# Attention output projection moved from fp32 to split float32r matmuls, with split operands kept in FFN scratch

A Trainium2 kernel in raw Bass, reviewed for correctness before it was run.

## The reference

~~~python
import numpy as np
import jax
import jax.numpy as jnp
def _softmax(x, axis=-1):
    return jax.nn.softmax(x, axis=axis)
def _gelu(x):
    return jax.nn.gelu(x, approximate=True)
def _silu(x):
    return jax.nn.silu(x)
def _sigmoid(x):
    return jax.nn.sigmoid(x)
def _layernorm(x, axis=-1, eps=1e-05):
    m = jnp.mean(x, axis=axis, keepdims=True)
    v = jnp.var(x, axis=axis, keepdims=True)
    return (x - m) / jnp.sqrt(v + eps)
def _scatter_add(tgt, idx, src, axis=0):
    return tgt.at[idx].add(src)
def _segment_sum(src, seg, n):
    return jax.ops.segment_sum(src, seg, n)
kernel_name = 'mk_xattn_ffn_d1_seqx_r8_de2672'
def setup_inputs(seed: int=0):
    np.random.seed(seed)
    _w = jnp.asarray
    def _rec_inputs():
        import jax
        import jax.numpy as jnp
        _rk = jax.random.key(seed)
        x = 7.22e-05 + 1 * jax.random.normal(jax.random.fold_in(_rk, 1), (32, 64, 256), jnp.float32)
        _lenS = 64 - jax.random.randint(jax.random.fold_in(_rk, 7), (32,), 0, max(1, 64 // 4) + 1, jnp.int32)
        _lenS2 = 64 - jax.random.randint(jax.random.fold_in(_rk, 8), (32,), 0, max(1, 64 // 4) + 1, jnp.int32)
        _ctx_1024P = jax.random.normal(jax.random.fold_in(_rk, 11), (32, 16, 128), jnp.float32)
        _ctx_1024c = jax.random.dirichlet(jax.random.fold_in(_rk, 511), 0.3 * jnp.ones((16,), jnp.float32), (32, 64))
        _ctx_1024t = jnp.einsum('bsk,bkd->bsd', _ctx_1024c, _ctx_1024P)
        _ctx_1024t = _ctx_1024t * jax.lax.rsqrt(jnp.mean(jnp.square(_ctx_1024t)) + 1e-12) * 0.953939
        ctx_1024 = -1.39393e-06 + 0.999914 * (_ctx_1024t + 0.3 * jax.random.normal(jax.random.fold_in(_rk, 611), (32, 64, 128), jnp.float32))
        fside_BxSx2_0 = jax.random.uniform(jax.random.fold_in(_rk, 12), (32, 64, 2), jnp.float32, 0.0, 0.999707)
        return (x, ctx_1024, fside_BxSx2_0)
    x, ctx_1024, fside_BxSx2_0 = _rec_inputs()
    def _L0_xattn_setup():
        import jax, jax.numpy as jnp
        import numpy as np
        DIM = 256
        CTX_DIM = 128
        N_HEADS = 32
        HEAD_DIM = DIM // N_HEADS
        POS_DIM = 2
        B, N, CTXN = (2, 256, 256)
        ROPE_BASE = 10000.0
        def apply_axial_rope(x, pos):
            b, n, h, d = x.shape
            p = pos.shape[-1]
            dpa = d // p
            half = dpa // 2
            freqs = ROPE_BASE ** (-jnp.arange(half, dtype=x.dtype) / half)
            ang = pos[..., :, None] * freqs
            cos = jnp.cos(ang)[:, :, None, :, :]
            sin = jnp.sin(ang)[:, :, None, :, :]
            xr = x.reshape(b, n, h, p, half, 2)
            x1, x2 = (xr[..., 0], xr[..., 1])
            out = jnp.stack([x1 * cos - x2 * sin, x1 * sin + x2 * cos], axis=-1)
            return out.reshape(b, n, h, d)
        key = jax.random.key(seed)
        ks = jax.random.split(key, 8)
        x = jax.random.normal(ks[0], (B, N, DIM), jnp.float32)
        ctx = jax.random.normal(ks[1], (B, CTXN, CTX_DIM), jnp.float32)
        pos_map = jax.random.uniform(ks[2], (B, N, POS_DIM), jnp.float32)
        ctx_pos_map = jax.random.uniform(ks[3], (B, CTXN, POS_DIM), jnp.float32)
        Wq = jax.random.normal(ks[4], (DIM, DIM), jnp.float32) / np.sqrt(DIM)
        Wkv = jax.random.normal(ks[5], (CTX_DIM, 2 * DIM), jnp.float32) / np.sqrt(CTX_DIM)
        Wout = jax.random.normal(ks[6], (DIM, DIM), jnp.float32) / np.sqrt(DIM)
        bout = jnp.zeros((DIM,), jnp.float32)
        return {'x': x, 'ctx': ctx, 'pos_map': pos_map, 'ctx_pos_map': ctx_pos_map, 'Wq': Wq, 'Wkv': Wkv, 'Wout': Wout, 'bout': bout}
    _L0_xattn_all = _L0_xattn_setup()
    _L0_xattn_in = {k: v for k, v in _L0_xattn_all.items() if k in ('Wq', 'Wkv', 'Wout', 'bout')}
    del _L0_xattn_all
    def _L0_ffn_setup():
        import jax, jax.numpy as jnp
        import numpy as np
        LN_EPS = 1e-05
        L2_EPS = 1e-12
        def _l2norm(v, axis):
            n = jnp.sqrt(jnp.sum(v * v, axis=axis, keepdims=True))
            return v / jnp.maximum(n, L2_EPS)
        key = jax.random.key(seed)
        ks = jax.random.split(key, 4)
        B, N, D, E, S, H = (8, 256, 256, 16, 128, 64)
        x = jax.random.normal(ks[0], (B, N, D), dtype=jnp.float32)
        mu = jax.random.normal(ks[1], (D, E, S), dtype=jnp.float32) / np.sqrt(D)
        W1 = jax.random.normal(ks[2], (E, D, H), dtype=jnp.float32) * np.sqrt(2.0 / D)
        W2 = jax.random.normal(ks[3], (E, H, D), dtype=jnp.float32) * np.sqrt(2.0 / (H + D))
        return {'x': x, 'gamma': jnp.ones((D,), jnp.float32), 'beta': jnp.zeros((D,), jnp.float32), 'mu': mu, 'scale': jnp.ones((1,), jnp.float32), 'W1': W1, 'b1': jnp.zeros((E, H), jnp.float32), 'W2': W2, 'b2': jnp.zeros((E, D), jnp.float32)}
    _L0_ffn_all = _L0_ffn_setup()
    _L0_ffn_in = {k: v for k, v in _L0_ffn_all.items() if k in ('gamma', 'beta', 'mu', 'scale', 'W1', 'b1', 'W2', 'b2')}
    del _L0_ffn_all
    return {'x': x, 'ctx_1024': ctx_1024, 'fside_BxSx2_0': fside_BxSx2_0, 'L0_xattn_Wq': _L0_xattn_in['Wq'], 'L0_xattn_Wkv': _L0_xattn_in['Wkv'], 'L0_xattn_Wout': _L0_xattn_in['Wout'], 'L0_xattn_bout': _L0_xattn_in['bout'], 'L0_ffn_gamma': _L0_ffn_in['gamma'], 'L0_ffn_beta': _L0_ffn_in['beta'], 'L0_ffn_mu': _L0_ffn_in['mu'], 'L0_ffn_scale': _L0_ffn_in['scale'], 'L0_ffn_W1': _L0_ffn_in['W1'], 'L0_ffn_b1': _L0_ffn_in['b1'], 'L0_ffn_W2': _L0_ffn_in['W2'], 'L0_ffn_b2': _L0_ffn_in['b2']}
def reference(x, ctx_1024, fside_BxSx2_0, L0_xattn_Wq, L0_xattn_Wkv, L0_xattn_Wout, L0_xattn_bout, L0_ffn_gamma, L0_ffn_beta, L0_ffn_mu, L0_ffn_scale, L0_ffn_W1, L0_ffn_b1, L0_ffn_W2, L0_ffn_b2):
    import jax
    import jax.numpy as jnp
    def _L0_xattn_ref(x, ctx, pos_map, ctx_pos_map, Wq, Wkv, Wout, bout):
        import jax, jax.numpy as jnp
        import numpy as np
        DIM = 256
        CTX_DIM = 128
        N_HEADS = 32
        HEAD_DIM = DIM // N_HEADS
        POS_DIM = 2
        B, N, CTXN = (2, 256, 256)
        ROPE_BASE = 10000.0
        def apply_axial_rope(x, pos):
            b, n, h, d = x.shape
            p = pos.shape[-1]
            dpa = d // p
            half = dpa // 2
            freqs = ROPE_BASE ** (-jnp.arange(half, dtype=x.dtype) / half)
            ang = pos[..., :, None] * freqs
            cos = jnp.cos(ang)[:, :, None, :, :]
            sin = jnp.sin(ang)[:, :, None, :, :]
            xr = x.reshape(b, n, h, p, half, 2)
            x1, x2 = (xr[..., 0], xr[..., 1])
            out = jnp.stack([x1 * cos - x2 * sin, x1 * sin + x2 * cos], axis=-1)
            return out.reshape(b, n, h, d)
        b, n, _ = x.shape
        ctx_n = ctx.shape[1]
        q = (x @ Wq).reshape(b, n, N_HEADS, HEAD_DIM)
        k, v = jnp.split(ctx @ Wkv, 2, axis=-1)
        k = k.reshape(b, ctx_n, N_HEADS, HEAD_DIM)
        v = v.reshape(b, ctx_n, N_HEADS, HEAD_DIM)
        q = apply_axial_rope(q, pos_map)
        k = apply_axial_rope(k, ctx_pos_map)
        scale = 1.0 / np.sqrt(HEAD_DIM).astype(np.float32)
        logits = jnp.einsum('bqhd,bkhd->bhqk', q, k) * scale
        w = jax.nn.softmax(logits, axis=-1)
        attn = jnp.einsum('bhqk,bkhd->bqhd', w, v)
        attn = attn.reshape(b, n, N_HEADS * HEAD_DIM)
        return attn @ Wout + bout
    def _L0_ffn_ref(x, gamma, beta, mu, scale, W1, b1, W2, b2):
        import jax, jax.numpy as jnp
        import numpy as np
        LN_EPS = 1e-05
        L2_EPS = 1e-12
        def _l2norm(v, axis):
            n = jnp.sqrt(jnp.sum(v * v, axis=axis, keepdims=True))
            return v / jnp.maximum(n, L2_EPS)
        B, N, D = x.shape
        _, E, S = mu.shape
        mean = jnp.mean(x, axis=-1, keepdims=True)
        var = jnp.mean(jnp.square(x - mean), axis=-1, keepdims=True)
        x_ln = (x - mean) / jnp.sqrt(var + LN_EPS) * gamma + beta
        x_n = _l2norm(x_ln, -1) * scale
        mu_n = _l2norm(mu, 0)
        logits = jnp.einsum('bnd,des->bnes', x_n, mu_n)
        dispatch = jax.nn.softmax(logits, axis=1)
        combine = jax.nn.softmax(logits.reshape(B, N, E * S), axis=-1)
        slot_in = jnp.einsum('bnd,bnes->besd', x_ln, dispatch)
        h = jax.nn.gelu(jnp.einsum('besd,edh->besh', slot_in, W1) + b1[None, :, None, :], approximate=False)
        slot_out = jnp.einsum('besh,ehd->besd', h, W2) + b2[None, :, None, :]
        out = jnp.einsum('bsd,bns->bnd', slot_out.reshape(B, E * S, D), combine)
        return out
    x = x + _L0_xattn_ref(_layernorm(x, axis=-1), ctx_1024, fside_BxSx2_0, fside_BxSx2_0, L0_xattn_Wq, L0_xattn_Wkv, L0_xattn_Wout, L0_xattn_bout)
    x = x + _L0_ffn_ref(_layernorm(x, axis=-1), L0_ffn_gamma, L0_ffn_beta, L0_ffn_mu, L0_ffn_scale, L0_ffn_W1, L0_ffn_b1, L0_ffn_W2, L0_ffn_b2)
    return x
_drawn_inputs = setup_inputs
def setup_inputs(seed=0):
    import zlib
    import numpy as np
    out = dict(_drawn_inputs(seed))
    spreads = {'L0_xattn_bout': (0.0, 0.1),
     'L0_ffn_gamma': (1.0, 0.6),
     'L0_ffn_beta': (0.0, 0.675),
     'L0_ffn_b1': (0.0, 0.8),
     'L0_ffn_b2': (0.0, 0.367)}
    factors = {'L0_ffn_mu': 8.0}
    for name, (base, spread) in spreads.items():
        noise = np.random.default_rng([zlib.crc32(name.encode()), seed]).standard_normal(out[name].shape)
        drawn = base * np.exp(spread * noise) if base else spread * noise
        out[name] = jnp.asarray(drawn.astype(out[name].dtype))
    for name, factor in factors.items():
        out[name] = (out[name] * factor).astype(out[name].dtype)
    return out
~~~

## The kernel before

This version passed the check below.

Parts that the change does not touch are left out, as marked.

~~~python
import concourse.bass as bass
from concourse import mybir
from contextlib import ExitStack
F32 = mybir.dt.float32
F32R = mybir.dt.float32r
ALU = mybir.AluOpType
ACT = mybir.ActivationFunctionType
AX = mybir.AxisListType
P = 128
BATCH, SEQ, DIM, CDIM = 32, 64, 256, 128
TILES = BATCH * SEQ // P
KD = DIM // P
HEADS, HD = 32, 8
EXPERTS, SLOTS, HID = 16, 128, 64
ES = EXPERTS * SLOTS
AHEAD = 4
BANK = 512
LN_EPS = 1e-5
L2_EPS = 1e-12
ROPE_FREQ = (1.0, 0.01)
SAFE = 80.0
GROUPS = 4
HC = HID + 1
VC = HD + 1
VBUF = 3
NQ = 4
LATE = 5
FIRST = 2
SUMS = 3
SPREAD = 8
# ... lines 31 to 34 left out
def build(nc, x, ctx_in, pos, Wq, Wkv, Wout, bout, gamma, beta, mu, scale, W1, b1, W2, b2, out):
    ctx = ExitStack()
    with ctx:
        def sb(name, *shape, dt=F32):
            return ctx.enter_context(nc.sbuf_tensor(name, list(shape), dt))
        def split(name, *shape):
            return sb(name + "_h", *shape, dt=F32R), sb(name + "_l", *shape, dt=F32R)
        def sem(name):
            return ctx.enter_context(nc.semaphore(name))
        ident = sb("ident", P, P)
        ones = sb("ones", P, P)
        wqkv = split("wqkv", P, KD + 2, DIM)
        wo = sb("wo", P, KD, DIM)
        mu_raw = sb("mu_raw", P, KD, ES)
        mun = split("mun", P, KD, ES)
        w12_raw = sb("w12_raw", P, 2, ES)
        w1 = split("w1", P, KD, EXPERTS * HID)
        w2 = split("w2", P, EXPERTS // 2, DIM)
        mu_r = sb("mu_r", P, 5, EXPERTS)
        b2s = sb("b2s", 96, DIM)
        b2w = sb("b2w", 96, DIM, dt=F32R)
        boutb = sb("boutb", P, DIM)
        scaleb = sb("scaleb", P, 1)
# ... lines 58 to 68 left out
        xa = sb("xa", P, TILES, DIM)
        ctile = sb("ctile", P, 8, CDIM)
        st1 = sb("st1", P, TILES, 6)
        ln1 = sb("ln1", P, 8, TILES)
        xl = sb("xl", P, 2, DIM)
        xn = sb("xn", P, 2, DIM)
        xT = split("xT", P, 2, 3, P)
        ra = sb("ra", P, 64, 8)
        rb = sb("rb", P, 64, 8)
        qkr = sb("qkr", P, 2, DIM)
        qT = sb("qT", P, 2, P)
        kT = sb("kT", P, 2, 4, P)
        vw = sb("vw", P, VBUF, 2, HEADS // 2, 2 * VC)
        mx = sb("mx", P, GROUPS, 8)
        pb = sb("pb", P, 2, GROUPS, 8, SEQ)
        pT = sb("pT", P, 16, P)
        rc = sb("rc", P, HEADS)
        on = sb("on", P, DIM)
        oT = sb("oT", P, DIM)
        st2 = sb("st2", P, TILES, 6)
        ln2 = sb("ln2", P, 8, TILES)
        ss = sb("ss", P, 2)
        sm2 = sb("sm2", P, 2, 8)
        rn = sb("rn", P, 2)
        xlT = split("xlT", P, KD, P)
        eb = sb("eb", P, EXPERTS, SLOTS)
        es = sb("es", P, EXPERTS)
        es3 = sb("es3", P, 96)
        rs = sb("rs", P, 2, 2)
        rh = sb("rh", P, EXPERTS, 2)
        gT = split("gT", P, EXPERTS // 2, P)
        esT = sb("esT", 96, P, dt=F32R)
        quad = ctx.enter_context(nc.psum_tensor("quad", [P, 4 * BANK], F32))
        bank = [quad[:, i * BANK:(i + 1) * BANK] for i in range(4)]
        bank += [ctx.enter_context(nc.psum_tensor(f"bank{i}", [P, BANK], F32)) for i in range(4, 8)]
        x_loaded = [sem("x_loaded0"), sem("x_loaded1"), sem("x_loaded2")]
        wqkv_loaded = sem("wqkv_loaded")
        small_loaded = sem("small_loaded")
        wo_loaded = sem("wo_loaded")
        pos_loaded = sem("pos_loaded")
        mu_loaded = sem("mu_loaded")
# ... lines 110 to 151 left out
        k_filled = sem("k_filled")
        k1_filled = sem("k1_filled")
        q_ready = sem("q_ready")
        k0_ready = sem("k0_ready")
        k1_ready = sem("k1_ready")
        hmask_step = sem("hmask_step")
        warmed = sem("warmed")
        s_filled = sem("s_filled")
        max_done = sem("max_done")
        sub_done = sem("sub_done")
        p_ready = sem("p_ready")
        pT_filled = sem("pT_filled")
        pT_ready = sem("pT_ready")
        o_filled = sem("o_filled")
        rc_done = sem("rc_done")
        on_ready = sem("on_ready")
        onT_filled = sem("onT_filled")
        oT_ready = sem("oT_ready")
        a_filled = sem("a_filled")
        x1_ready = sem("x1_ready")
        st2_ready = sem("st2_ready")
        var_step = sem("var_step")
        var_ready = sem("var_ready")
        r2_step = sem("r2_step")
        r2_ready = sem("r2_ready")
        z_ready = sem("z_ready")
        aff_step = sem("aff_step")
        xl_ready = sem("xl_ready")
        ss_ready = sem("ss_ready")
        ss_clamped = sem("ss_clamped")
        rn_step = sem("rn_step")
        rn_ready = sem("rn_ready")
        xlT_filled = sem("xlT_filled")
        xlT_split = sem("xlT_split")
        xlT_ready = sem("xlT_ready")
        l_filled = sem("l_filled")
        e_ready = sem("e_ready")
# ... lines 189 to 212 left out
        stored = [sem("stored0"), sem("stored1")]
        x_d = x.rearrange("b s d -> (b s) d").rearrange("(t p) d -> p t d", p=P)
        ctx_d = ctx_in.rearrange("b s d -> (b s) d").rearrange("(t p) d -> p t d", p=P)
        pos_d = pos.rearrange("b s c -> (b s) c").rearrange("(t p) c -> p t c", p=P)
        out_d = out.rearrange("b s d -> (b s) d").rearrange("(t p) d -> p t d", p=P)
        def row(v, n):
            return v.rearrange("(a d) -> a d", a=1).broadcast_to([P, n])
        PER = BANK // (2 * HC)
        HG = [range(i, min(i + PER, EXPERTS)) for i in range(0, EXPERTS, PER)]
        GG = [(HG[i][0], HG[min(i + 1, len(HG) - 1)][-1] + 1) for i in range(0, len(HG), 2)]
        LB0 = (0, 1, 2, 5)
        HB = (4, 5, 0, 1, 2, 3)
        GB = (6, 4)
        NT = 16
        def flat(t):
            return (t if isinstance(t, bass.AP) else t[:]).rearrange("p a b -> p (a b)")
        wqkv_raw = flat(pT)[:, 0:(KD + 2) * DIM].rearrange("p (k n) -> p k n", n=DIM)
        w1_raw, w2_raw = w12_raw[:, 0, :], w12_raw[:, 1, :]
        musq = [flat(eb), w12_raw[:, 0, :]]
        mu_rb = flat(eb)
        eblk = flat(pT).rearrange("p (m e j) -> p m e j", m=4, j=32)
        eT = mu_raw[:, 0, :].rearrange("p (a e j) -> p a e j", a=4, j=32)
        b1b = mu_raw[:, 1, 0:EXPERTS * HID].rearrange("p (e h) -> p e h", h=HID)
        gammab = mu_raw[:, 1, 1024:1024 + DIM]
        betab = mu_raw[:, 1, 1024 + DIM:1024 + 2 * DIM]
        w12f = flat(w12_raw)
        XW = EXPERTS * 2 * HC
        xw = w12f[:, 0:XW].rearrange("p (e c) -> p e c", c=2 * HC)
        yo = w12f[:, XW:XW + 2 * DIM].rearrange("p (a d) -> p a d", d=DIM)
        sq = w12f[:, XW + 2 * DIM:XW + 3 * DIM]
        hb = pb[:, 1].rearrange("p g h k -> p (g h k)").rearrange("p (e b h) -> p e b h", b=2, h=HID)
        block = ctx.enter_context(nc.Block())
        @block.sync
        def _(sp):
            def load_ctx(i, t0, t1):
                wait(sp, xT_filled, t1 - 8)
                sp.dma_start(ctile[:, t0 % 8:t0 % 8 + t1 - t0, :], ctx_d[:, t0:t1, :]).then_inc(ctx_loaded[i], 16)
# ... lines 250 to 263 left out
            sp.dma_start(xa[:, AHEAD:TILES, :], x_d[:, AHEAD:TILES, :]).then_inc(x_loaded[2], 16)
            for k in range(KD):
                sp.dma_start(w1_raw[:, k * 1024:(k + 1) * 1024].rearrange("p (e h) -> p e h", h=HID),
                             W1[:, k * P:(k + 1) * P, :].rearrange("e p h -> p e h")).then_inc(w12_loaded[k], 16)
# ... lines 268 to 270 left out
            sp.dma_start(scaleb[:], row(scale, 1)).then_inc(small_loaded, 16)
            sp.dma_start(wo[:], Wout.rearrange("(k p) n -> p k n", p=P)).then_inc(wo_loaded, 16)
            sp.dma_start(mu_raw[:], mu.rearrange("(k p) e s -> p k (e s)", p=P)).then_inc(mu_loaded, 16)
            load_ctx(2, 8, 12)
            load_ctx(3, 12, 16)
            sp.wait_ge(mu_ready, NQ * KD)
            sp.dma_start(b1b.rearrange("p e h -> p (e h)"), row(b1.rearrange("e h -> (e h)"), EXPERTS * HID))\
                .then_inc(wb_loaded, 16)
# ... lines 279 to 291 left out
        def _(pool):
# ... lines 293 to 321 left out
            def norm_x(t):
                wait(pool, xT_filled, t - 1)
                g.tensor_scalar(xn[:, t % 2, :], xa[:, t, :], ln1[:, 4, t].unsqueeze(1), ln1[:, 6, t].unsqueeze(1),
                                ALU.subtract, ALU.mult).then_inc(xn_ready, 1)
            def add_bout(t):
                g.tensor_tensor(xa[:, t, :], xa[:, t, :], boutb[:], ALU.add).then_inc(xb_ready, 1)
            def rope_sums(t):
# ... lines 329 to 338 left out
            def split_pool(raw, halves, base, done):
                high, low = halves
                g.tensor_copy(high, raw).then_inc(split_step, 1)
                pool.wait_ge(split_step, base + 1)
                g.tensor_tensor(low, raw, high.bitcast(F32), ALU.subtract).then_inc(done, 1)
            def split_w(j):
                raw, halves, c = (w1_raw, w1, j) if j < NQ else (w2_raw, w2, j - NQ)
                if j in (0, 2, 4):
                    pool.wait_ge(w12_loaded[j // 2], 16)
                cols = slice(c * BANK, (c + 1) * BANK)
                split_pool(raw[:, cols], [flat(h)[:, cols] for h in halves], j, w12_ready)
            def square_mu(c):
                if c == 0:
                    pool.wait_ge(mu_loaded, 16)
                cols = slice(c * BANK, (c + 1) * BANK)
                pool.wait_ge(w12_ready, c + 1)
                for k in range(KD):
                    g.tensor_tensor(musq[k][:, cols], mu_raw[:, k, cols], mu_raw[:, k, cols], ALU.mult)\
                        .then_inc(musq_ready, 1)
                pool.wait_ge(musq_ready, c * 3 + 2)
                g.tensor_tensor(musq[0][:, cols], musq[0][:, cols], musq[1][:, cols], ALU.add).then_inc(musq_ready, 1)
            def mu_norms():
                pool.wait_ge(muss_clamped, NQ)
                R = [mu_r[:, i, :] for i in range(5)]
# ... lines 363 to 369 left out
            def scale_mu(c, k):
                if k == 0:
                    pool.wait_ge(rb_ready, c + 1)
                cols, n = slice(c * BANK, (c + 1) * BANK), c * KD + k
                g.tensor_tensor(mu_raw[:, k, cols], mu_raw[:, k, cols], mu_rb[:, cols], ALU.mult)\
                    .then_inc(muscale_step, 1)
                pool.wait_ge(muscale_step, n + 1)
                split_pool(mu_raw[:, k, cols], [h[:, k, cols] for h in mun], 2 * NQ + n, mu_ready)
            def step(s, *work):
# ... lines 379 to 383 left out
                    pool.wait_ge(r1_ready, 4)
                if s + 3 < TILES:
                    norm_x(s + 3)
                    add_bout(s + 3)
                for what, at in work:
                    what(*at)
            pool.wait_ge(var1_ready, 1)
            deviations(ln1, 0, FIRST, r1_step, 0, r1_ready)
            pool.wait_ge(var1_ready, 2)
            deviations(ln1, FIRST, AHEAD, r1_step, 5, r1_ready)
            pool.wait_ge(r1_ready, 2)
            pool.wait_ge(xn_ready, 2)
            norm_x(2)
            split_w(0)
            pool.wait_ge(var1_ready, 3)
            deviations(ln1, AHEAD, 2 * AHEAD, r1_step, 10, r1_ready)
            pool.wait_ge(bout_loaded, 16)
            pool.wait_ge(r1_ready, 3)
            step(0, (add_bout, (0,)), (add_bout, (1,)), (add_bout, (2,)))
            step(1, (split_w, (1,)), (square_mu, (0,)))
            step(2, (split_w, (2,)), (square_mu, (1,)))
            step(3, (split_w, (3,)), (square_mu, (2,)))
            step(4, (square_mu, (3,)))
            step(5, (split_w, (4,)))
            step(6, (split_w, (5,)), (split_w, (6,)))
            step(7, (mu_norms, ()), (split_w, (7,)))
            for c in range(NQ):
                step(SPREAD + c, (scale_mu, (c, 0)), (scale_mu, (c, 1)))
            step(12, (clear_xw, ()))
            step(13)
            pool.wait_ge(var_ready, 1)
            deviations(ln2, 0, TILES - LATE, r2_step, 0, r2_ready)
            step(14)
            def affine(t, p):
                pool.wait_ge(z_ready, t + 1)
                g.tensor_tensor(xl[:, p, :], xl[:, p, :], gammab, ALU.mult).then_inc(aff_step, 1)
                pool.wait_ge(aff_step, t + 1)
# ... lines 421 to 440 left out
            pool.wait_ge(b2_split, 1)
            g.tensor_tensor(b2w[32:64, :], b2s[32:64, :], b2w[32:64, :].bitcast(F32), ALU.subtract).then_inc(b2_ready, 1)
            pool.wait_ge(b2_ready, 1)
            for t in range(2):
# ... lines 445 to 459 left out
        def _(act):
            a = nc.scalar
            act.dma_start(wqkv_raw[:, 0:KD, :], Wq.rearrange("(k p) n -> p k n", p=P)).then_inc(wqkv_loaded, 16)
            act.dma_start(wqkv_raw[:, KD:KD + 2, :], Wkv.rearrange("p (k n) -> p k n", k=2)).then_inc(wqkv_loaded, 16)
            act.wait_ge(wqkv_loaded, 32)
            a.copy(flat(wqkv[0]), flat(wqkv_raw)).then_inc(wqkv_step, 1)
            act.wait_ge(ang_ready, 1)
            a.activation(ang[:], ang[:], ACT.Sin).then_inc(sin_ready, 1)
# ... lines 468 to 471 left out
            def pT_copy(t, gr, b=None):
                b = 6 + gr % 2 if b is None else b
                act.wait_ge(pT_filled, t * 4 + gr + 1)
                if gr == 0:
                    wait(act, o_filled, t)
                a.copy(pT[:, 4 * gr:4 * gr + 4, :].rearrange("p a b -> p (a b)"), bank[b][:])\
                    .then_inc(pT_ready, 1)
            def v_copy(t):
                act.wait_ge(v_filled, t + 1)
                wait(act, o_filled, t - VBUF + 1)
                for b in range(2):
                    for j in range(2):
                        src = bank[6][64 * b:64 * b + 64, 0:DIM].rearrange(
                            "p (n j d) -> p n j d", j=2, d=HD)[:, :, j, :]
                        a.copy(vw[64 * j:64 * j + 64, t % VBUF, b, :, j * VC:j * VC + HD], src).then_inc(v_ready, 1)
            def q_copy(t):
                act.wait_ge(q_filled, t + 1)
                wait(act, s_filled, t * 4)
                a.copy(qT[:], bank[6][:, DIM:2 * DIM].rearrange("p (j n) -> p j n", j=2)).then_inc(q_ready, 1)
            def k1_copy(t):
                for j in range(4):
                    a.activation(kT[:, 1, j, :], bank[5][:, 3 * P:4 * P], ACT.Copy, scale=hmask[:, j:j + 1])\
                        .then_inc(k1_ready, 1)
            def oT_copy(t, b=5):
                act.wait_ge(onT_filled, t + 1)
                a.copy(oT[:], bank[b][:, 0:DIM]).then_inc(oT_ready, 1)
            def xT_high(t):
                act.wait_ge(xT_filled, t + 1)
                a.copy(flat(xT[0][:, t % 2]), bank[7][:, 0:3 * P]).then_inc(xT_split, 1)
            def rb_copy(c):
                act.wait_ge(rb_filled, c + 1)
                a.copy(mu_rb[:, c * BANK:(c + 1) * BANK], bank[6][:]).then_inc(rb_ready, 1)
            def first_step():
                exp_group(0, 0)
                exp_group(0, 1)
                pT_copy(0, 0)
                xT_high(2)
                v_copy(1)
                pT_copy(0, 1, 4)
                q_copy(1)
                k1_copy(1)
                exp_group(0, 2)
                exp_group(0, 3)
            def step(s, norms=None):
# ... lines 516 to 551 left out
            def xlT_high(t):
                act.wait_ge(xlT_filled, t + 1)
                a.copy(flat(xlT[0]), bank[6][:, 0:DIM]).then_inc(xlT_split, 1)
            def gelus(t):
                for i, (e0, e1) in enumerate(GG):
                    act.wait_ge(hn_ready, t * len(HG) + min(2 * i + 2, len(HG)))
                    a.activation(hb[:, e0:e1], hb[:, e0:e1], ACT.Gelu).then_inc(h_ready, 1)
            def esT_high(t, b=7):
                act.wait_ge(esT_filled, t + 1)
                a.copy(esT[:], bank[b][0:96, 0:P]).then_inc(esT_split, 1)
            def gT_high(t):
                for c in range(2):
                    act.wait_ge(g_filled, t * 2 + c + 1)
                    a.copy(gT[0][:, 4 * c:4 * c + 4, :].rearrange("p a b -> p (a b)"), bank[GB[c]][:])\
                        .then_inc(gT_split, 1)
            def ffn_step(s, p, last=False, sums=True):
# ... lines 568 to 605 left out
        def _(dve):
# ... lines 607 to 611 left out
            def moments(st, L, t0, t1, var_scale, var_bias, step, base, done):
                L = [L[:, i, t0:t1] for i in range(8)]
                st = [st[:, t0:t1, i] for i in range(6)]
                v.tensor_tensor(L[0], st[1], st[4], ALU.add).then_inc(step, 1)
                v.tensor_tensor(L[1], st[1], st[4], ALU.subtract).then_inc(step, 1)
                v.tensor_tensor(L[2], st[2], st[5], ALU.add).then_inc(step, 1)
                dve.wait_ge(step, base + 3)
# ... lines 619 to 633 left out
            PI = 3.141592653589793
            PI32 = 3.1415925
            TURN_HI, ROUND = 6.28125, 12582912.0
            TURN_LO = 2 * PI - TURN_HI
# ... lines 638 to 644 left out
            dve.wait_ge(ang_step, 4)
            v.tensor_scalar(turns[:], turns[:], ROUND, None, ALU.subtract).then_inc(ang_step, 1)
            dve.wait_ge(ang_step, 5)
            af, tf = (z[:].rearrange("p a t c f -> p (a t c f)") for z in (ang, turns))
# ... lines 649 to 655 left out
            def xT_low(t):
                dve.wait_ge(xT_split, t + 1)
                v.tensor_tensor(flat(xT[1][:, t % 2]), bank[7][:, 0:3 * P], flat(xT[0][:, t % 2]).bitcast(F32), ALU.subtract)\
                    .then_inc(xT_ready, 1)
            def rope_products(t):
# ... lines 661 to 670 left out
            def softmax_max(t, gr):
                dve.wait_ge(s_filled, t * 4 + gr + 2)
                v.reduce_max(mx[:, gr:gr + 2, :].rearrange("p g h -> p (g h)"),
                             quad[:, gr * BANK:(gr + 2) * BANK].rearrange("p (h k) -> p h k", k=SEQ), AX.X)\
                    .then_inc(max_done, 2)
            def softmax_sub(t, gr):
                dve.wait_ge(max_done, t * 4 + gr + 2)
                v.tensor_tensor(pb[:, t % 2, gr:gr + 2].rearrange("p g h k -> p (g h) k"),
                                quad[:, gr * BANK:(gr + 2) * BANK].rearrange("p (h k) -> p h k", k=SEQ),
                                mx[:, gr:gr + 2, :].rearrange("p g h -> p (g h)").unsqueeze(2)
                                .broadcast_to([P, 16, SEQ]), ALU.subtract).then_inc(sub_done, 2)
            def normalise(t):
                dve.wait_ge(o_filled, t + 1)
                o = bank[4][:, 0:HEADS * VC].rearrange("p (h c) -> p h c", c=VC)
                v.reciprocal(rc[:], o[:, :, HD]).then_inc(rc_done, 1)
                dve.wait_ge(rc_done, t + 1)
                v.tensor_tensor(on[:].rearrange("p (h d) -> p h d", d=HD), o[:, :, 0:HD],
                                rc[:].unsqueeze(2).broadcast_to([P, HEADS, HD]), ALU.mult).then_inc(on_ready, 1)
            def residual(t, b=5):
                dve.wait_ge(a_filled, t + 1)
                dve.wait_ge(xb_ready, t + 1)
                v.tensor_tensor(xa[:, t, :], bank[b][:, 0:DIM], xa[:, t, :], ALU.add).then_inc(x1_ready, 1)
            def stats(t):
                dve.wait_ge(x1_ready, t + 1)
                v.bn_stats(st2[:, t, :], xa[:, t, :]).then_inc(st2_ready, 1)
            def mu_clamp(q):
                dve.wait_ge(muss_ready, q + 1)
                v.tensor_scalar(mu_r[:, 0, 4 * q:4 * q + 4], bank[7][:, 3 * P:3 * P + 4], L2_EPS * L2_EPS, None, ALU.max)\
                    .then_inc(muss_clamped, 1)
            def first_step():
                softmax_max(0, 0)
                softmax_sub(0, 0)
                rope_products(1)
                softmax_max(0, 2)
                xT_low(2)
                softmax_sub(0, 2)
                k_copy(1)
            def step(s, norms=None):
# ... lines 709 to 712 left out
                if s + 1 == TILES:
                    xlT_copy(0)
                    clamp(0, 0)
                if s >= 2:
                    residual(s - 2)
                if s + 2 < TILES:
                    xT_low(s + 2)
                if norms is not None:
                    mu_clamp(norms)
                softmax_max(s, 2)
                if s + 1 == TILES:
                    softmax_sub(s, 2)
                if s + 1 < TILES:
                    k_copy(s + 1)
                if s >= 1:
                    normalise(s - 1)
                if s + 1 < TILES:
                    softmax_sub(s, 2)
                if s <= 4:
                    stats1(2 * AHEAD + 2 * (s - 1), 2 * AHEAD + 2 * s)
                if s == 4:
                    dve.wait_ge(st1_ready, TILES)
                    moments(st1, ln1, 2 * AHEAD, TILES, 1.0, LN_EPS, var1_step, 21, var1_ready)
                if s >= 2:
                    stats(s - 2)
            def center(t, p):
                wait(dve, xlT_filled, t - 1)
                v.tensor_scalar(xl[:, p, :], xa[:, t, :], ln2[:, 4, t].unsqueeze(1), ln2[:, 6, t].unsqueeze(1),
                                ALU.subtract, ALU.mult).then_inc(z_ready, 1)
            def clamp(t, p):
                dve.wait_ge(ss_ready, t + 1)
                wait(dve, rn_ready, t - 1)
                v.tensor_scalar(sm2[:, p, 0:1], ss[:, p:p + 1], L2_EPS * L2_EPS, None, ALU.max)\
                    .then_inc(ss_clamped, 1)
            def xlT_copy(t):
                dve.wait_ge(xlT_split, t + 1)
                v.tensor_tensor(flat(xlT[1]), bank[6][:, 0:DIM], flat(xlT[0]).bitcast(F32), ALU.subtract)\
                    .then_inc(xlT_ready, 1)
            def norm_x(t):
                v.tensor_scalar(xn[:, t, :], xa[:, t, :], ln1[:, 4, t].unsqueeze(1), ln1[:, 6, t].unsqueeze(1),
                                ALU.subtract, ALU.mult).then_inc(xn_ready, 1)
            def rope_sums(t):
                dve.wait_ge(ropeab_done, t * 2 + 2)
# ... lines 756 to 766 left out
            dve.wait_ge(wqkv_step, 1)
            v.tensor_tensor(flat(wqkv[1]), flat(wqkv_raw), flat(wqkv[0]).bitcast(F32), ALU.subtract)\
                .then_inc(wqkv_ready, 1)
            xT_low(0)
# ... lines 771 to 847 left out
            def esT_low(t, b=7):
                dve.wait_ge(esT_split, t + 1)
                v.tensor_tensor(esT[64:96, :], bank[b][64:96, 0:P], esT[64:96, :].bitcast(F32),
                                ALU.subtract).then_inc(esT_ready, 1)
            def gT_low(t, c):
                high, low = (h[:, 4 * c:4 * c + 4, :].rearrange("p a b -> p (a b)") for h in gT)
                dve.wait_ge(gT_split, t * 2 + c + 1)
                v.tensor_tensor(low, bank[GB[c]][:], high.bitcast(F32), ALU.subtract).then_inc(gT_ready, 1)
            def finish(t, p):
                dve.wait_ge(y_filled, t + 1)
                dve.wait_ge(rs_step, t * 2 + 2)
                wait(dve, stored[p], (t - p) * 8)
                v.scalar_tensor_tensor(out=yo[:, p, :], in0=bank[7][:, 0:DIM], scalar=rs[:, p, 1:2], in1=xa[:, t, :],
                                       op0=ALU.mult, op1=ALU.add).then_inc(yo_ready, 1)
            def ffn_step(s, p, last=False, ahead=True, first=False):
                if not first:
                    finish(s - 1, 1 - p)
                if not last:
# ... lines 866 to 880 left out
                for c in range(4):
                    turn_e(s + 1, c)
                    if ahead:
                        sum_e(s + 1, c)
                if not ahead:
                    sum_e(s + 1, 0)
                gT_low(s, 0)
                esT_low(s)
                gT_low(s, 1)
                if ahead:
                    row_sum(s + 1, 1 - p)
                xw_copy(s + 1, 0)
                xw_copy(s + 1, 1)
            sum_e(0, 0)
            residual(TILES - 2)
            sum_e(0, 1)
            sum_e(0, 2)
            normalise(TILES - 1)
            stats(TILES - 2)
            for c in range(4):
                turn_e(0, c)
            dve.wait_ge(wb_loaded, 96)
            dve.wait_ge(xw_const, 2)
            xw_copy(0, 0)
            xw_copy(0, 1)
            residual(TILES - 1, 7)
            sum_e(0, 3)
            row_sum(0, 0)
            stats(TILES - 1)
            ffn_step(0, 0, first=True)
            dve.wait_ge(st2_ready, TILES)
            moments(st2, ln2, TILES - LATE, TILES, 1 + LN_EPS, LN_EPS * LN_EPS, var_step, 7, var_ready)
            ffn_step(1, 1)
            dve.wait_ge(r2_ready, 2)
            with dve.Fori(1, TILES // 2 - 1) as i:
                for p in range(2):
                    ffn_step(i * 2 + p, p)
# ... lines 918 to 921 left out
        def _(pe):
            mm = nc.tensor.matmul
            pe.wait_ge(consts_pool, 4)
            def mm3(o, a, b, first=True, last=True):
                mm(o, a[1], b[0], start=first, stop=False)
                mm(o, a[0], b[1], start=False, stop=False)
                return mm(o, a[0], b[0], start=False, stop=last)
            def transpose_x(t):
                pe.wait_ge(xn_ready, t + 1)
# ... lines 931 to 935 left out
                wait(pe, pT_ready, (t - 2) * 4)
                for k in range(KD):
                    nc.tensor.transpose(bank[7][:, k * P:(k + 1) * P], xn[:, t % 2, k * P:(k + 1) * P], ident[:])
                nc.tensor.transpose(bank[7][:, 2 * P:3 * P], ctile[:, t % 8, :], ident[:]).then_inc(xT_filled, 1)
            def project_qk(t):
# ... lines 941 to 945 left out
                wait(pe, on_ready, t - 2)
                for k in range(KD):
                    mm3(bank[4][:, 0:DIM], [h[:, t % 2, k, :] for h in xT], [h[:, k, :] for h in wqkv],
                        first=(k == 0), last=(k == KD - 1))
                mm3(bank[4][:, DIM:2 * DIM], [h[:, t % 2, KD, :] for h in xT], [h[:, KD, :] for h in wqkv])\
                    .then_inc(qk_filled, 1)
            def project_v(t):
                wait(pe, pT_ready, max((t - 1) * 4 - 1, 1) if t else 0)
                mm3(bank[6][:, 0:DIM], [h[:, t % 2, KD, :] for h in xT], [h[:, KD + 1, :] for h in wqkv])\
                    .then_inc(v_filled, 1)
            def transpose_kq(t):
# ... lines 957 to 968 left out
            def logits(t):
# ... lines 970 to 973 left out
                for half in range(2):
                    for b in range(2):
                        for g in range(GROUPS):
                            rows, cols = slice(32 * g, 32 * g + 32), slice(64 * b, 64 * b + 64)
                            m = mm(bank[g][cols, 256 * half:256 * half + 256].rearrange("p (j n) -> p j n", j=4),
                                   qT[rows, half, cols], kT[rows, half, :, cols], start=True, stop=True)
                            if half and b:
# ... lines 981 to 1005 left out
            def attend(t, g0):
# ... lines 1007 to 1011 left out
                for g in (g0, g0 + 1):
                    for half in range(2):
                        for r in range(2):
                            n = (half * GROUPS + g) * 2 + r
                            for b in range(2):
                                m = mm(bank[4][64 * b:64 * b + 64, n * 2 * VC:(n + 1) * 2 * VC],
                                       pT[:, 4 * g + 2 * half + r, 64 * b:64 * b + 64], vw[:, t % VBUF, b, n, :],
                                       start=True, stop=True)
                if g0:
                    m.then_inc(o_filled, 1)
            def transpose_o(t, b=5):
                pe.wait_ge(on_ready, t + 1)
                pe.wait_ge(k1_ready, min(t + 3, TILES) * 4)
                wait(pe, x1_ready, t - 1 if b == 5 else 0)
                if t + 1 == TILES:
                    pe.wait_ge(xlT_ready, 1)
                for k in range(KD):
                    m = nc.tensor.transpose(bank[b][:, k * P:(k + 1) * P], on[:, k * P:(k + 1) * P], ident[:])
                m.then_inc(onT_filled, 1)
            def project_out(t, b=5):
                pe.wait_ge(oT_ready, t + 1)
                for k in range(KD):
                    m = mm(bank[b][:, 0:DIM], oT[:, k * P:(k + 1) * P], wo[:, k, :], start=(k == 0), stop=(k == KD - 1))
                m.then_inc(a_filled, 1)
            def mu_sums(q):
                pe.wait_ge(musq_ready, q * 3 + 3)
                for e in range(4):
                    c = 4 * q + e
                    m = mm(bank[7][:, 3 * P + e:3 * P + e + 1], musq[0][:, c * SLOTS:(c + 1) * SLOTS], ones[:, 0:1],
                           start=True, stop=True)
                m.then_inc(muss_ready, 1)
            def spread_norms(c):
                pe.wait_ge(mur_ready, 1)
                pe.wait_ge(pT_ready, (SPREAD + c) * 4 - 1)
                for e in range(4):
                    m = mm(bank[6][:, e * SLOTS:(e + 1) * SLOTS],
                           mu_r[:, 1, 4 * c + e].unsqueeze(1).broadcast_to([P, P]), ident[:], start=True, stop=True)
                m.then_inc(rb_filled, 1)
            def first_step():
                logits(0)
                project_qk(1)
                transpose_p(0, 0)
                transpose_x(2)
                transpose_p(0, 1, 4)
                project_v(1)
                transpose_kq(1)
                project_qk(2)
            def step(s):
                logits(s)
                transpose_p(s - 1, 2)
                transpose_p(s - 1, 3)
                if SPREAD <= s < SPREAD + NQ:
                    spread_norms(s - SPREAD)
                if s >= 2:
                    if s == 2:
                        pe.wait_ge(wo_loaded, 16)
                    project_out(s - 2)
                if s >= 1:
                    pe.wait_ge(pT_ready, s * 4)
                if SUMS <= s < SUMS + NQ:
                    mu_sums(s - SUMS)
                if s + 2 < TILES:
                    transpose_x(s + 2)
                if SPREAD <= s < SPREAD + NQ:
                    pe.wait_ge(rb_ready, s - SPREAD + 1)
                if s + 1 < TILES:
                    project_v(s + 1)
                else:
                    pe.wait_ge(pT_ready, s * 4 - 1)
                    transpose_xl(0, 0)
                if s >= 1:
                    attend(s - 1, 0)
                if s + 1 < TILES:
                    transpose_kq(s + 1)
                if s >= 1:
                    attend(s - 1, 2)
                if s + 1 == TILES:
                    pe.wait_ge(mu_ready, NQ * KD)
                transpose_p(s, 0)
                if s + 1 == TILES:
# ... lines 1092 to 1103 left out
            def transpose_xl(t, p):
                pe.wait_ge(xl_ready, t + 1)
                for k in range(KD):
                    m = nc.tensor.transpose(bank[6][:, k * P:(k + 1) * P], xl[:, p, k * P:(k + 1) * P], ident[:])
                m.then_inc(xlT_filled, 1)
            def slot_logits(t, chunks=range(4), banks=HB):
                pe.wait_ge(xlT_ready, t + 1)
                for c in chunks:
                    if banks is HB:
                        pe.wait_ge(hn_ready, (t - 1) * len(HG) + c + 1)
                    for k in range(KD):
                        m = mm3(bank[banks[c]][:], [h[:, k, :] for h in xlT],
                                [h[:, k, c * BANK:(c + 1) * BANK] for h in mun], first=(k == 0), last=(k == KD - 1))
                    m.then_inc(l_filled, 1)
            def expand(t, c):
                if c == 0:
                    pe.wait_ge(e_ready, t * 4 + 3)
                for k in range(KD):
                    m = mm3(bank[2 + c][:], [h[:, k, :] for h in xlT],
                            [h[:, k, c * BANK:(c + 1) * BANK] for h in w1], first=(k == 0), last=(k == KD - 1))
                m.then_inc(xw_filled, 1)
            def dispatch(t):
                pe.wait_ge(xw_ready, t * 4 + 4)
                pe.wait_ge(e_ready, t * 4 + 4)
                for i, gr in enumerate(HG):
                    for n, e in enumerate(gr):
                        m = mm(bank[HB[i]][:, n * 2 * HC:(n + 1) * 2 * HC], eb[:, e, :], xw[:, e, :],
                               start=True, stop=True)
                    m.then_inc(h_filled, 1)
# ... lines 1133 to 1153 left out
            def contract(t, last):
# ... lines 1155 to 1166 left out
                m.then_inc(y_filled, 1)
            def ffn_step(s, p, last=False, first=False):
                if not last:
                    transpose_xl(s + 1, 1 - p)
# ... lines 1171 to 1211 left out
_INS = ['x', 'ctx_1024', 'fside_BxSx2_0', 'L0_xattn_Wq', 'L0_xattn_Wkv', 'L0_xattn_Wout', 'L0_xattn_bout',
        'L0_ffn_gamma', 'L0_ffn_beta', 'L0_ffn_mu', 'L0_ffn_scale', 'L0_ffn_W1', 'L0_ffn_b1', 'L0_ffn_W2',
        'L0_ffn_b2']
def kernel(**inputs):
# ... lines 1216 to 1221 left out
    for name in _INS:
        a = _np.ascontiguousarray(inputs[name])
        arrays[f"in_{name}"] = a
        args.append(nc.dram_tensor(f"in_{name}", a.shape, _mybir.dt.from_np(a.dtype), kind="ExternalInput").ap())
    out = nc.dram_tensor("out", (BATCH, SEQ, DIM), F32, kind="ExternalOutput").ap()
# ... lines 1227 to 1230 left out
~~~

## The change

The output projection should run as three float32r matmuls per contraction chunk (`mm3`), as the other split projections do, instead of one fp32 matmul. Pool splits `wo` once into a rounded high part and a remainder. ScalarE rounds the transposed attention output into `oT_h`, and VectorE subtracts to get its low part. The split weights and the low part borrow `gT`, which the FFN needs only later, so SBUF use does not grow.

~~~diff
--- before.py
+++ after.py
@@ -83,9 +83,9 @@
         pb = sb("pb", P, 2, GROUPS, 8, SEQ)
         pT = sb("pT", P, 16, P)
         rc = sb("rc", P, HEADS)
         on = sb("on", P, DIM)
-        oT = sb("oT", P, DIM)
+        oT_h = sb("oT_h", P, KD, P, dt=F32R)
         st2 = sb("st2", P, TILES, 6)
         ln2 = sb("ln2", P, 8, TILES)
         ss = sb("ss", P, 2)
         sm2 = sb("sm2", P, 2, 8)
@@ -166,8 +166,11 @@
         rc_done = sem("rc_done")
         on_ready = sem("on_ready")
         onT_filled = sem("onT_filled")
         oT_ready = sem("oT_ready")
+        oT_split = sem("oT_split")
+        wo_step = sem("wo_step")
+        wo_ready = sem("wo_ready")
         a_filled = sem("a_filled")
         x1_ready = sem("x1_ready")
         st2_ready = sem("st2_ready")
         var_step = sem("var_step")
@@ -227,8 +230,10 @@
         def flat(t):
             return (t if isinstance(t, bass.AP) else t[:]).rearrange("p a b -> p (a b)")
         wqkv_raw = flat(pT)[:, 0:(KD + 2) * DIM].rearrange("p (k n) -> p k n", n=DIM)
         w1_raw, w2_raw = w12_raw[:, 0, :], w12_raw[:, 1, :]
+        wos = [flat(h)[:, 0:KD * DIM].rearrange("p (k n) -> p k n", n=DIM) for h in gT]
+        oT = [oT_h[:], flat(gT[0])[:, KD * DIM:KD * DIM + DIM].rearrange("p (k n) -> p k n", n=P)]
         musq = [flat(eb), w12_raw[:, 0, :]]
         mu_rb = flat(eb)
         eblk = flat(pT).rearrange("p (m e j) -> p m e j", m=4, j=32)
         eT = mu_raw[:, 0, :].rearrange("p (a e j) -> p a e j", a=4, j=32)
@@ -398,9 +403,14 @@
             pool.wait_ge(var1_ready, 3)
             deviations(ln1, AHEAD, 2 * AHEAD, r1_step, 10, r1_ready)
             pool.wait_ge(bout_loaded, 16)
             pool.wait_ge(r1_ready, 3)
-            step(0, (add_bout, (0,)), (add_bout, (1,)), (add_bout, (2,)))
+            def split_wo():
+                pool.wait_ge(wo_loaded, 16)
+                g.tensor_copy(flat(wos[0]), flat(wo)).then_inc(wo_step, 1)
+                pool.wait_ge(wo_step, 1)
+                g.tensor_tensor(flat(wos[1]), flat(wo), flat(wos[0]).bitcast(F32), ALU.subtract).then_inc(wo_ready, 1)
+            step(0, (add_bout, (0,)), (add_bout, (1,)), (add_bout, (2,)), (split_wo, ()))
             step(1, (split_w, (1,)), (square_mu, (0,)))
             step(2, (split_w, (2,)), (square_mu, (1,)))
             step(3, (split_w, (3,)), (square_mu, (2,)))
             step(4, (square_mu, (3,)))
@@ -493,9 +503,9 @@
                     a.activation(kT[:, 1, j, :], bank[5][:, 3 * P:4 * P], ACT.Copy, scale=hmask[:, j:j + 1])\
                         .then_inc(k1_ready, 1)
             def oT_copy(t, b=5):
                 act.wait_ge(onT_filled, t + 1)
-                a.copy(oT[:], bank[b][:, 0:DIM]).then_inc(oT_ready, 1)
+                a.copy(flat(oT[0]), bank[b][:, 0:DIM]).then_inc(oT_split, 1)
             def xT_high(t):
                 act.wait_ge(xT_filled, t + 1)
                 a.copy(flat(xT[0][:, t % 2]), bank[7][:, 0:3 * P]).then_inc(xT_split, 1)
             def rb_copy(c):
@@ -685,8 +695,12 @@
                 v.reciprocal(rc[:], o[:, :, HD]).then_inc(rc_done, 1)
                 dve.wait_ge(rc_done, t + 1)
                 v.tensor_tensor(on[:].rearrange("p (h d) -> p h d", d=HD), o[:, :, 0:HD],
                                 rc[:].unsqueeze(2).broadcast_to([P, HEADS, HD]), ALU.mult).then_inc(on_ready, 1)
+            def oT_low(t, b=5):
+                dve.wait_ge(oT_split, t + 1)
+                v.tensor_tensor(flat(oT[1]), bank[b][:, 0:DIM], flat(oT[0]).bitcast(F32), ALU.subtract)\
+                    .then_inc(oT_ready, 1)
             def residual(t, b=5):
                 dve.wait_ge(a_filled, t + 1)
                 dve.wait_ge(xb_ready, t + 1)
                 v.tensor_tensor(xa[:, t, :], bank[b][:, 0:DIM], xa[:, t, :], ALU.add).then_inc(x1_ready, 1)
@@ -727,8 +741,10 @@
                 if s >= 1:
                     normalise(s - 1)
                 if s + 1 < TILES:
                     softmax_sub(s, 2)
+                if s >= 1:
+                    oT_low(s - 1)
                 if s <= 4:
                     stats1(2 * AHEAD + 2 * (s - 1), 2 * AHEAD + 2 * s)
                 if s == 4:
                     dve.wait_ge(st1_ready, TILES)
@@ -895,8 +911,9 @@
             residual(TILES - 2)
             sum_e(0, 1)
             sum_e(0, 2)
             normalise(TILES - 1)
+            oT_low(TILES - 1, 7)
             stats(TILES - 2)
             for c in range(4):
                 turn_e(0, c)
             dve.wait_ge(wb_loaded, 96)
@@ -1030,9 +1047,10 @@
                 m.then_inc(onT_filled, 1)
             def project_out(t, b=5):
                 pe.wait_ge(oT_ready, t + 1)
                 for k in range(KD):
-                    m = mm(bank[b][:, 0:DIM], oT[:, k * P:(k + 1) * P], wo[:, k, :], start=(k == 0), stop=(k == KD - 1))
+                    m = mm3(bank[b][:, 0:DIM], [h[:, k, :] for h in oT], [h[:, k, :] for h in wos],
+                            first=(k == 0), last=(k == KD - 1))
                 m.then_inc(a_filled, 1)
             def mu_sums(q):
                 pe.wait_ge(musq_ready, q * 3 + 3)
                 for e in range(4):
@@ -1063,9 +1081,9 @@
                 if SPREAD <= s < SPREAD + NQ:
                     spread_norms(s - SPREAD)
                 if s >= 2:
                     if s == 2:
-                        pe.wait_ge(wo_loaded, 16)
+                        pe.wait_ge(wo_ready, 1)
                     project_out(s - 2)
                 if s >= 1:
                     pe.wait_ge(pT_ready, s * 4)
                 if SUMS <= s < SUMS + NQ:
~~~

## The check

The check is the build for the chip, then a run in the instruction-level simulator with its race detector on. The run must end, and the outputs must be finite and agree with the reference within bounds. The ways it can end:

A. it passes
B. a data race: two accesses to the same memory (SBUF, PSUM or DRAM) that nothing orders, a PSUM bank conflict among them
C. a semaphore race: a wait that different increments can meet, or an increment or clear that is not ordered with a wait and can change what the wait sees
D. deadlock or hang: instructions wait on each other for ever, whether the build finds the cycle, the simulator stops, or the run times out
E. NaN or inf turns up in an output or on the way
F. wrong values: finite, but they differ from the reference by more than the check allows
G. a read of memory that was never written or still holds another tile's data, or an access out of bounds
H. the build refuses the kernel: no space, an operand or instruction that the hardware rules do not allow, or a check of the builder such as low-precision accumulation
I. the chip stops the program with an error

## The review, before the run

**Borrowed space.** `gT` is a pair of [128, 8, 128] F32R tensors, 1024 columns each. `wos` takes columns 0:512 of both, and `oT[1]` takes 512:768 of `gT[0]`, so they do not overlap.
- The next writers are `gT_high(0)`, which waits on `g_filled`, and `gT_low`, which waits on `gT_split`.
- The matmuls behind `g_filled` depend on `gelus(0)`, hence on VectorE's `ffn_step(0)`. That follows `residual(TILES - 1, 7)`, which waits `a_filled` 16. Every read by `project_out` is therefore finished.
- No visible alias uses `gT` earlier.

**Weights.** `split_wo` waits `wo_loaded`, then waits `wo_step` between copy and subtraction. PE waits `wo_ready` at s == 2, before the first `project_out(0)`.
- The new Pool wait in step 0 is safe on the visible SP stream. The `wo` DMA is issued before `mu_raw`, which `square_mu(0)` already needs in Pool step 1. The `load_ctx` calls that wait on `xT_filled` come after both.

**Counts.** `oT_split` gets one ScalarE increment per tile. `oT_low` runs for t = 0..14 in VectorE steps 1..15, plus `oT_low(TILES - 1, 7)`. That makes 16 increments of `oT_ready` against waits of t + 1. Each semaphore has one incrementing engine.

**Reuse of `oT`.**
- `transpose_o(t)` follows `project_out(t - 1)` on PE, so `oT_copy(t)` cannot overwrite a live `oT_h`.
- That same `project_out` waited for `oT_ready`, so VectorE's read of the old `oT_h` is also over.
- VectorE rewrites `oT[1]` only after `residual(t - 1)` has waited `a_filled` t.

**Bank 5.** The new VectorE read falls between `oT_copy` and `project_out`.
- On PE, the next steps touch banks 0-3 for logits, 4 for `project_qk`, and 6 and 7 for `transpose_p`. The next bank 5 write is `project_out` itself, behind `oT_ready`; `transpose_kq` comes later still.
- ScalarE's `k1_copy` is finished, because `transpose_o` waits `k1_ready`. Its next bank 5 read needs that later `transpose_kq`.
- Tile 0's fourth logits chunk (`LB0[3]` = 5) has to follow `residual(TILES - 2)`, as before.

**Bank 7, last tile.** `transpose_o(15, 7)`, `oT_copy`, `oT_low`, `project_out`, `residual` form one chain. `expand` uses banks 2 and 3 and does not collide.

**Deadlock, the least trusted place.** `oT_low(s - 1)` now blocks VectorE in step s until ScalarE has run `oT_copy(s - 1)`, and ScalarE's `step` body is not shown.
- `transpose_o(s - 1)` sits in the omitted end of PE step s. It needs `on_ready` s, `k1_ready` min(s + 2, TILES)*4 and `x1_ready` s - 2.
- `normalise(s - 1)`, `k_copy(s + 1)` and `softmax_sub(s, 2)` all precede `oT_low` on VectorE. ScalarE may therefore place the copy before, between or after `exp_group(s, 2)` and `(s, 3)`, or even after next step's `pT_copy(s, 2)` and `(s, 3)`.
- Only a copy placed behind `exp_group(s + 1, 0)` would close a cycle. The placement of `oT_low` argues against that.
- Pool waits `var1_ready` 4 for `norm_x(8)`. VectorE supplies it at s == 4 after `oT_low(3)`, which needs `rope_sums(5)` from Pool step 4, so there is no cycle.
- In the tail, `oT_low(15, 7)` precedes `turn_e` and `xw_copy`. `expand` itself waits only for `e_ready`. On PE, a cycle would need `transpose_o(15, 7)` behind `dispatch(0)`, which is unlikely.

**Shapes and dtypes.** The bank holds two 128-column chunks, which match `oT_h` [P, KD, P]. `wos` keeps `wo`'s k, n order. All operands of `mm3` are written as F32R. The subtraction has one PSUM input, within the limit in the Trainium skill, "PSUM — Partial Sum Buffer". SBUF size is unchanged, and three semaphores are added.

**Numerics.** Three products drop only low × low, the same scheme as the QKV projection. `start` is set once at k == 0, and no other accumulation group is open in the bank.

Chances: A 0.76, B 0.06, C 0.01, D 0.10, E 0.01, F 0.02, G 0.01, H 0.03, I 0.00.
Forecast: A

## The result

The version passed the check.

## An earlier try

An earlier version of this change was refused by the build:

~~~text
AssertionError: ran out of SBUF while allocating tensor gT_h (dt.float32r[128, 8, 128]); need 4096B, have 3712B (base=225632, top=229344)
  line 1244, in kernel: build(nc, *args, out)
  line 100, in build: gT = split("gT", P, EXPERTS // 2, P)
  line 41, in split: return sb(name + "_h", *shape, dt=F32R), sb(name + "_l", *shape, dt=F32R)
  line 39, in sb: return ctx.enter_context(nc.sbuf_tensor(name, list(shape), dt))
~~~

From that version to this one:

~~~diff
--- before.py
+++ after.py
@@ -39,19 +39,18 @@
             return ctx.enter_context(nc.sbuf_tensor(name, list(shape), dt))
         def split(name, *shape):
             return sb(name + "_h", *shape, dt=F32R), sb(name + "_l", *shape, dt=F32R)
         def sem(name):
             return ctx.enter_context(nc.semaphore(name))
         ident = sb("ident", P, P)
         ones = sb("ones", P, P)
         wqkv = split("wqkv", P, KD + 2, DIM)
         wo = sb("wo", P, KD, DIM)
-        wos = split("wos", P, KD, DIM)
         mu_raw = sb("mu_raw", P, KD, ES)
         mun = split("mun", P, KD, ES)
         w12_raw = sb("w12_raw", P, 2, ES)
         w1 = split("w1", P, KD, EXPERTS * HID)
         w2 = split("w2", P, EXPERTS // 2, DIM)
         mu_r = sb("mu_r", P, 5, EXPERTS)
         b2s = sb("b2s", 96, DIM)
         b2w = sb("b2w", 96, DIM, dt=F32R)
         boutb = sb("boutb", P, DIM)
@@ -79,19 +78,19 @@
         qkr = sb("qkr", P, 2, DIM)
         qT = sb("qT", P, 2, P)
         kT = sb("kT", P, 2, 4, P)
         vw = sb("vw", P, VBUF, 2, HEADS // 2, 2 * VC)
         mx = sb("mx", P, GROUPS, 8)
         pb = sb("pb", P, 2, GROUPS, 8, SEQ)
         pT = sb("pT", P, 16, P)
         rc = sb("rc", P, HEADS)
         on = sb("on", P, DIM)
-        oT = split("oT", P, KD, P)
+        oT_h = sb("oT_h", P, KD, P, dt=F32R)
         st2 = sb("st2", P, TILES, 6)
         ln2 = sb("ln2", P, 8, TILES)
         ss = sb("ss", P, 2)
         sm2 = sb("sm2", P, 2, 8)
         rn = sb("rn", P, 2)
         xlT = split("xlT", P, KD, P)
         eb = sb("eb", P, EXPERTS, SLOTS)
         es = sb("es", P, EXPERTS)
         es3 = sb("es3", P, 96)
@@ -226,18 +225,20 @@
         GG = [(HG[i][0], HG[min(i + 1, len(HG) - 1)][-1] + 1) for i in range(0, len(HG), 2)]
         LB0 = (0, 1, 2, 5)
         HB = (4, 5, 0, 1, 2, 3)
         GB = (6, 4)
         NT = 16
         def flat(t):
             return (t if isinstance(t, bass.AP) else t[:]).rearrange("p a b -> p (a b)")
         wqkv_raw = flat(pT)[:, 0:(KD + 2) * DIM].rearrange("p (k n) -> p k n", n=DIM)
         w1_raw, w2_raw = w12_raw[:, 0, :], w12_raw[:, 1, :]
+        wos = [flat(h)[:, 0:KD * DIM].rearrange("p (k n) -> p k n", n=DIM) for h in gT]
+        oT = [oT_h[:], flat(gT[0])[:, KD * DIM:KD * DIM + DIM].rearrange("p (k n) -> p k n", n=P)]
         musq = [flat(eb), w12_raw[:, 0, :]]
         mu_rb = flat(eb)
         eblk = flat(pT).rearrange("p (m e j) -> p m e j", m=4, j=32)
         eT = mu_raw[:, 0, :].rearrange("p (a e j) -> p a e j", a=4, j=32)
         b1b = mu_raw[:, 1, 0:EXPERTS * HID].rearrange("p (e h) -> p e h", h=HID)
         gammab = mu_raw[:, 1, 1024:1024 + DIM]
         betab = mu_raw[:, 1, 1024 + DIM:1024 + 2 * DIM]
         w12f = flat(w12_raw)
         XW = EXPERTS * 2 * HC
~~~

## Why

**Space, where the earlier try decides.** That version gave the split weights and the low half of `oT` their own tensors. These took 2 x 2 x 256 x 4 = 4096 B and 1024 B per partition. The build stopped at `gT_h`: "need 4096B, have 3712B (base=225632, top=229344)". Without those 5120 B the base there is 220512. `gT_h`, `gT_l` and `esT` need 4096 + 4096 + 512 = 8704 B, which ends at 229216 and leaves 128 B. Neither the weights nor the 1024 B low half would fit on its own, so both are borrowed.

**The borrowed columns.** `wos` takes columns 0:512 of both halves of `gT`. `oT[1]` starts at `KD * DIM` = 512 of `gT[0]` and ends at 768 of 1024. Without that offset, the first `oT_low` would have written over the first 256 columns of the high weights (not run).

**End of the loan.** In the FFN, `gT_low` comes on VectorE after `residual(TILES - 1, 7)`, which waits `a_filled` 16. By then every `project_out` has read the borrowed columns. For `gT_high` on ScalarE, the order passes through `g_filled`. The PE lines behind that count are left out, and there the race-free run is the evidence.

**Weights ready.** Pool waits `wo_loaded`, copies, waits `wo_step`, subtracts and increments `wo_ready`. PE now waits `pe.wait_ge(wo_ready, 1)` before its first `project_out`. The old wait on `wo_loaded` names only the DMA; keeping it would have left PE with no direct wait on Pool's two writes (not run). The new Pool wait in step 0 is safe because SP issues the `wo` DMA before `load_ctx(2, 8, 12)` and `load_ctx(3, 12, 16)`, the two loads shown that wait on transposes.

**The PSUM handover.** Bank 5 passes through `onT_filled`, `oT_split` and `oT_ready`. On the lines shown, PE's next write to columns 0:256 after `transpose_o(t)` is in `project_out(t)`, after `pe.wait_ge(oT_ready, t + 1)`. That count now comes from VectorE's subtraction, which itself waited for ScalarE's copy, so both reads are over. For the last tile, `oT_low(TILES - 1, 7)` names bank 7, as `residual(TILES - 1, 7)` does. With the default bank 5 it would have read a bank that `LB0` gives to the FFN logits (not run).

**Reuse of the operands.** `oT_h` is rewritten by `oT_copy(t)`, which waits for `transpose_o(t)`. PE runs that after `project_out(t - 1)`. VectorE rewrites `oT[1]` for tile t after `residual(t - 1)`, which waited `a_filled` t.

**No cycle.** VectorE is a new waiter. In its step s, `normalise(s - 1)` and `softmax_sub(s, 2)` stand before `oT_low(s - 1)`. PE's `transpose_o(s - 1)` waits `on_ready` s, which `normalise(s - 1)` has already given. If `oT_low(s - 1)` stood before `normalise(s - 1)`, VectorE would wait for ScalarE's copy, ScalarE for PE's transpose, and PE for `normalise(s - 1)`, queued behind the waiting VectorE instruction (not run).

**Counts.** `oT_split` and `oT_ready` each rise by one per tile. `oT_low` covers tiles 0 to 14 in steps 1 to 15 and tile 15 in the tail, against waits of t + 1.

**Numbers.** `mm3` sums three products and drops low times low. `start` is set once, at k == 0. `wos` keeps the k, n order of `wo`.

**Not settled.** ScalarE's `step` body is left out, so that the place of `oT_copy` there closes no cycle is known only from the run ending. No error margin or time is printed. The earlier try stopped while tensors were being allocated, so it says nothing about ordering.

## On a chip

On a chip, two engines touching one PSUM bank and quadrant at once raise an error and can return wrong data, even when both only read (the Trainium skill, "PSUM — Partial Sum Buffer"); here ScalarE's copy and VectorE's subtraction read the same columns, and the code orders them through `oT_split`. Whether float32r rounding on silicon matches the simulator closely enough for the split to keep its accuracy rests on nothing shown.

## The review in hindsight

The forecast was right. The step that decided it was placing the new VectorE wait in queue order: "`normalise(s - 1)`, `k_copy(s + 1)` and `softmax_sub(s, 2)` all precede `oT_low` on VectorE". Together with the loan check ending at `a_filled` 16, it covered a new cycle and an overlap with the FFN, as far as the printed code allows; ScalarE's order stayed open.

One sentence is too strong: "Only a copy placed behind `exp_group(s + 1, 0)` would close a cycle." A copy behind ScalarE's `v_copy(s + 2)` would close one too. PE runs `project_v(s + 2)` after `project_out(s - 1)` in its step s + 1, and `project_out` waits for `oT_ready`. That cycle was already possible before the change, so the sentence holds at most for new cycles through VectorE's wait.

"SBUF size is unchanged" is correct, since 1024 B of `oT` became 1024 B of `oT_h`. The review gave no sum, and the sum from the earlier try's error text gives only 128 B free.

## What to carry to other kernels

When new operands borrow a tensor that a later phase owns, add up the column ranges and find the wait that ends the last borrowed read before the owner's first write. When a one-engine copy becomes a copy on one engine and a subtraction on another, move the consumer's wait to the last producer, and check that this producer itself waits for the first. Then check that everything the chain needs stands earlier in the second engine's queue. Before giving a split operand its own tensors, add its bytes per partition to those still to be allocated.
